# A change to a kernel

A Trainium2 kernel in Tile. Each change is traced through the code before it is run; then its result is given, and at the end why.

## The inputs

The reference program's inputs, by name, type and shape:

~~~text
x: float32 [32, 512, 64]
adj: float32 [512, 512]
L0_gnn_weight_self: float32 [64, 64]
L0_gnn_weight_neighbor: float32 [64, 64]
L0_gnn_bias: float32 [64]
L1_gnn_net_params: float32 [8192]
L2_gnn_W: float32 [64, 64]
L2_gnn_a: float32 [128]
L3_gnn_Wh: float32 [8, 64, 128]
L3_gnn_bh: float32 [8, 128]
L3_gnn_W_out: float32 [1024, 64]
L3_gnn_b_out: float32 [64]
~~~

## The kernel

This version passes the check below. Parts that the changes do not touch are left out, as marked.

~~~python
from contextlib import ExitStack
import concourse.bass as bass
import concourse.tile as tile
from concourse import mybir
from concourse.masks import make_identity
from concourse._compat import with_exitstack
F32 = mybir.dt.float32
AF = mybir.ActivationFunctionType
OP = mybir.AluOpType
AX = mybir.AxisListType
PSUM = bass.MemoryType.PSUM
P = 128
# ... lines 13 to 34 left out
):
    nc = tc.nc
    B, N, F = x.shape
    C = N // P
    H, _, D = w_heads.shape
    G = min(8, B)
    NG = B // G
    F2 = 2 * F
    Q = P // 32
    const = ctx.enter_context(tc.tile_pool(name="const", bufs=1))
    xpool = ctx.enter_context(tc.tile_pool(name="xpool", bufs=1))
    tiny = ctx.enter_context(tc.tile_pool(name="tiny", bufs=4))
    ident = const.tile([P, P], F32, name="ident")
# ... lines 48 to 52 left out
    early = ctx.enter_context(tc.tile_pool(name="early", bufs=1))
# ... lines 54 to 57 left out
    xs = [xpool.tile([P, G, C, F], F32, name=f"x{g}") for g in range(NG)]
# ... lines 59 to 85 left out
    b_out2 = const.tile([P, 1], F32, name="b_out2")
    wh_sb = const.tile([P, H, D], F32, name="wh_sb")
# ... lines 88 to 94 left out
    for g in range(1, NG):
        load_x(g, 0, G)
    wo_sb = const.tile([P, H, F], F32, name="wo_sb")
    nc.sync.dma_start(wo_sb, w_out.rearrange("(h d) f -> d h f", d=D))
    bh_raw = setup.tile([H, D], F32, name="bh_raw")
    nc.gpsimd.dma_start(bh_raw, b_heads)
    wgv = setup.tile([P, F + 1], F32, name="wgv")
    bh = const.tile([P, H], F32, name="bh")
    m2 = const.tile([P, H, F], F32, name="m2")
    bh01 = const.tile([P, H], F32, name="bh01")
    wa1 = setup.tile([P, P], F32, name="wa1")
    adj_t_ctx = ExitStack()
    adj_t_pool = adj_t_ctx.enter_context(tc.tile_pool(name="adjt", bufs=1))
# ... lines 108 to 110 left out
    BC = B * C
# ... lines 112 to 114 left out
    least_out = const.tile([P, B // 2], F32, name="least_out")
# ... lines 116 to 120 left out
    def scales():
        own = tiny.tile([P, C], F32, name="own_edge")
        for c in range(C):
            d = row_pair("d")[:, 0, :P]
            nc.vector.scalar_tensor_tensor(
                d, adj_p[:, c, c], 1.0, ident, op0=OP.mult, op1=OP.mult,
# ... lines 127 to 134 left out
        nc.vector.tensor_tensor(root_d, root_d, root, OP.add)
        nc.vector.tensor_scalar(root_d, root_d, 0.5, None, op0=OP.mult)
        ones = row_pair("ones")[:, 0, :P]
        nc.vector.memset(ones, 1.0)
        ps = acc("urow_ps", [P, N])
        for c in range(C):
            d = row_pair("d")[:, 0, :P]
            nc.vector.tensor_scalar(d, ident, root_d[:, c : c + 1], None, op0=OP.mult)
# ... lines 143 to 145 left out
        nc.scalar.copy(urow, ps)
    def judge_rows(c):
        both, t = row_pair("edge"), row_pair("t")[:, 0]
# ... lines 149 to 161 left out
        nc.vector.tensor_reduce(
            sound[:, 2 + C + c : 3 + C + c], both.rearrange("p k n -> p (k n)"), AX.X, OP.min
        )
    def halves(k):
        return slice(k * F, (k + 1) * F)
    def row_pair(name):
        return pairs_of[0].tile([P, 2, N], F32, name=name, tag="row")
    acc_of, pairs_of = [], []
    def acc(name, shape):
        return acc_of[0].tile(shape, F32, name=name, tag=acc_of[1])
    def judge():
        own = tiny.tile([P, 1], F32, name="own")
        nc.vector.tensor_reduce(own, sound, AX.X, OP.min)
        ps = acc("own_ps", [1, P])
        nc.tensor.transpose(ps, own, ident)
        nc.vector.tensor_reduce(unsound, ps, AX.X, OP.min)
        nc.vector.tensor_scalar(unsound, unsound, 0.0, None, op0=OP.is_equal)
    def order_adj():
        for c in range(C):
            (nc.vector.tensor_copy if c % 2 == 0 else nc.scalar.copy)(
                adj_p[:, c], adj_raw[:, c].rearrange("p (q k) -> p k q", k=C)
            )
    def transpose_adj(ps):
        for k in range(C):
            pt = ps.tile([P, N], F32, name="pt", tag="ps")
            for c in range(C):
                nc.tensor.transpose(pt[:, c * P : (c + 1) * P], adj_p[:, c, k, :], ident)
            nc.scalar.copy(adj_t[:, k, :], pt)
    def gat_weights():
        pw = acc("wgT_ps", [P, F2])
        nc.tensor.transpose(pw, wg2, ident)
        for k in range(2):
            nc.scalar.copy(wgv[halves(k), :F], pw[halves(k), halves(k)])
        pa = acc("wa_ps", [P, 2])
        nc.tensor.matmul(pa, lhsT=wg2, rhs=a12, start=True, stop=True)
        wa = setup.tile([P, 2], F32, name="wa")
        nc.scalar.copy(wa, pa)
# ... lines 199 to 202 left out
        pz = acc("size_ps", [P, 2])
# ... lines 204 to 208 left out
    def flow_weights():
        whT = pairs_of[0].tile([P, H, 2, F], F32, name="whT", tag="row")
        pt = acc("whT_ps", [P, H, F])
        for h in range(H):
            nc.tensor.transpose(pt[:, h], wh_sb[:F, h, :], ident[:F, :F])
        for k in range(2):
            nc.scalar.copy(whT[:, :, k], pt)
        pm = acc("m2_ps", [P, H, F])
        for h in range(H):
# ... lines 218 to 223 left out
            )
        nc.scalar.copy(m2, pm)
        pb = acc("bh_ps", [P, H])
        nc.tensor.transpose(pb, bh_raw, ident[:H, :H])
        nc.scalar.copy(bh, pb)
        nc.scalar.mul(bh01, pb, 0.01)
        nc.vector.tensor_reduce(
            least[:, BC : BC + 1], m2.rearrange("p h f -> p (h f)"), AX.X, OP.min,
            apply_absolute_value=True,
        )
    def pair_transpose(ps_pool, sb_tile, h, tag, evac, ps_tag="ps"):
        pt = ps_pool.tile([P, N], F32, name=f"{tag}_ps", tag=ps_tag)
        for c in range(C):
            nc.tensor.transpose(pt[:, c * P : (c + 1) * P], h[:, c], ident)
# ... lines 238 to 251 stand in the diff
    ones = const.tile([P, 32], F32, name="ones32")
    nc.gpsimd.memset(ones, 1.0)
    class Pair:
        def begin(self):
# ... lines 256 to 276 stand in the diff
            ps = ps_s.tile([P, 2, N], F32, name="s_ps")
            self.s_ps[r] = ps
            for k in range(2):
                nc.tensor.matmul(
                    ps[:, k], lhsT=g[halves(k), r * P : (r + 1) * P], rhs=x[halves(k), :],
                    start=True, stop=True,
                )
        def maxima(self, r):
            if r == 0:
                self.begin()
            ps = self.s_ps.pop(r)
            self.p[r] = pbuf.tile([P, 2, N], F32, name="p_att")
            for k in range(2):
                at = k * C + r
                nc.vector.tensor_tensor_reduce(
                    out=self.p[r][:, k], in0=ps[:, k], in1=flow_neg[:, r], scale=-1.0,
                    scalar=BIG, op0=OP.add, op1=OP.min, accum_out=self.top[:, at : at + 1],
                )
        def spread_out(self):
            t = tiny.tile([P, 32], F32, name="top_t")
            nc.vector.transpose(t, self.top)
            self.top_row = dram.tile([2 * C, P], F32, name="top_row")
            for q in range(Q):
                nc.sync.dma_start(
                    self.top_row[:, q * 32 : (q + 1) * 32], t[q * 32 : q * 32 + 2 * C, :]
                )
        def spread_in(self):
            self.topb = wk.tile([P, 2, N], F32, name="topb")
            nc.sync.dma_start(
                self.topb.rearrange("p k n -> p (k n)"),
                self.top_row.rearrange("(o r) p -> o (r p)", o=1).to_broadcast([P, 2 * N]),
            )
        def shift(self, r):
            nc.gpsimd.tensor_tensor(self.p[r], self.p[r], self.topb, OP.subtract)
        def exps(self, r):
            nc.scalar.activation(self.p[r], self.p[r], AF.Exp, scale=-1.0)
        def values(self, j):
            if j == 0:
                self.av = ps_v.tile([P, N], F32, name="av")
            for k in range(2):
                nc.tensor.matmul(
                    self.av[halves(k), :], lhsT=self.v(k, j), rhs=self.p[j][:, k],
                    start=(j == 0), stop=(j == C - 1),
                )
        def totals(self):
            ps = ps_m.tile([P, N], F32, name="tot_ps", tag="m")
            for j in range(C):
                for k in range(2):
                    q = (2 * k + j % 2) * 32
                    nc.tensor.matmul(
                        ps[q : q + 32, :], lhsT=ones, rhs=self.p[j][:, k],
                        start=(j < 2), stop=(j >= 2),
                    )
            self.tot = wk.tile([P, N], F32, name="tot", bufs=1)
            nc.scalar.copy(self.tot, ps)
        def totals_out(self):
            self.tot_row = dram.tile([Q, N], F32, name="tot_row")
            for q in range(Q):
                nc.sync.dma_start(self.tot_row[q : q + 1, :], self.tot[q * 32 : q * 32 + 1, :])
        def totals_in(self):
            self.parts = tiny.tile([P, 2, 2, C], F32, name="parts")
            nc.sync.dma_start(
                self.parts.rearrange("p k h r -> p (k h) r"),
                self.tot_row.rearrange("q (p r) -> p q r", r=C),
            )
        def recips(self):
            rec = tiny.tile([P, 2, C], F32, name="rec_flow")
            nc.vector.tensor_reduce(
                rec, self.parts.rearrange("p k h r -> p k r h"), AX.X, OP.add
            )
            nc.vector.reciprocal(rec, rec)
            self.rec_row = dram.tile([2, N], F32, name="rec_row")
            nc.sync.dma_start(self.rec_row.rearrange("k (p r) -> p k r", r=C), rec)
        def recips_in(self):
            self.recb = wk.tile([P, N], F32, name="recb", bufs=1)
            for k in range(2):
                nc.sync.dma_start(
                    self.recb[halves(k), :], self.rec_row[k : k + 1].to_broadcast([F, N])
                )
# ... lines 356 to 367 stand in the diff
        hx = {}
        cat = {}
# ... lines 370 to 381 stand in the diff
                for c in range(C):
                    nc.scalar.activation(
# ... lines 384 to 391 stand in the diff
                h = Heads.hn[b]
                hs = Heads.hs[b] = early.tile([P, C, 2, F], F32, name="hs3", bufs=2)
                for c in range(C):
                    nc.scalar.mul(
                        hs[:, c], h[:, c, None].to_broadcast([P, 2, F]), root_d[:, c : c + 1]
                    )
# ... lines 398 to 481 stand in the diff
                nc.tensor.transpose(ps[:, c], self.gT[:, c * P : (c + 1) * P], ident)
            self.gV = wk.tile([P, C, P], F32, name="gV", bufs=1)
            nc.scalar.copy(self.gV, ps)
# ... lines 485 to 525 stand in the diff
            n = src.shape[0]
            nc.tensor.transpose(ps[:rows, :n], src, ident[:n, :n])
            return ps[:rows, :n]
        own = tiny.tile([P, 1], F32, name="own")
        nc.vector.tensor_reduce(own, least, AX.X, OP.min)
        two = tiny.tile([1, 2], F32, name="two")
        nc.vector.tensor_reduce(two[:, 0:1], across(own, 1, "own_ps"), AX.X, OP.min)
        best = tiny.tile([B // 2, 2], F32, name="best")
        nc.vector.tensor_reduce(
            best,
            across(least_out, B // 2, "out_ps").rearrange("b (k f) -> b k f", k=2),
            AX.X, OP.max,
        )
        worst = tiny.tile([B // 2, 1], F32, name="worst")
        nc.vector.tensor_reduce(worst, best, AX.X, OP.min)
        nc.vector.tensor_reduce(
            two[:, 1:2], across(worst, 1, "worst_ps"), AX.X, OP.min
        )
        flag = tiny.tile([1, 1], F32, name="flag")
        nc.vector.tensor_reduce(flag, two, AX.X, OP.min)
        nc.vector.scalar_tensor_tensor(
# ... lines 547 to 629 stand in the diff
        tc.tile_pool(name="ln_a", bufs=3) as lnp,
        tc.tile_pool(name="h_a", bufs=6) as hap,
        tc.tile_pool(name="work_a", bufs=2) as work,
        tc.tile_pool(name="ps_a", bufs=4, space=PSUM) as ps_t,
        tc.tile_pool(name="ps_o", bufs=2, space=PSUM) as ps_o,
        tc.tile_pool(name="ps_g", bufs=2, space=PSUM) as ps_g,
    ):
        M = B // 2
        def pair_of(i):
            b = 2 * i
            return xs[b // G][:, b % G : b % G + 2]
        def centre(to, i):
            x4 = pair_of(i)
            mean = tiny.tile([P, 2, C], F32, name="mean", bufs=B // 2 + 12)
            nc.vector.tensor_reduce(mean, x4, AX.X, OP.add)
# ... lines 645 to 649 left out
        class Norm:
            def __init__(self, i):
                self.i = i
            def a(self):
                self.h = hap.tile([P, C, 2, F], F32, name="hn")
# ... lines 655 to 666 left out
        class Spread:
# ... lines 668 to 670 left out
            def add(self, n):
                nc.vector.tensor_reduce(self.var[:, len(self.norms)], n.sq, AX.X, OP.add)
                self.norms.append(n)
            def root(self):
                self.m = len(self.norms)
                if self.m:
                    self.std = tiny.tile([P, 4, 2, C], F32, name="std")
                    nc.scalar.activation(
                        self.std[:, : self.m], self.var[:, : self.m], AF.Sqrt,
                        bias=eps, scale=1.0 / F,
                    )
            def turn(self):
                if self.m:
                    rstd = tiny.tile([P, 4, 2, C], F32, name="rstd", bufs=B // 2 + 9)
# ... lines 685 to 694 left out
        def copied(p, tag):
            t = work.tile([P, N], F32, name=tag)
            nc.scalar.copy(t, p)
            return t
        def flipped(h, tag):
            return pair_transpose(
                ps_t, lambda n: work.tile([P, N], F32, name=n), h, tag, nc.scalar.copy
# ... lines 702 to 714 left out
        class Gat:
# ... lines 716 to 719 left out
            def prepare(self):
# ... lines 721 to 723 left out
                for b in range(2 * C):
                    for k in range(2):
                        nc.tensor.matmul(
                            self.wh_ps[b // C][halves(k), b % C],
                            lhsT=self.ht[halves(k), b * F : (b + 1) * F],
                            rhs=wgv[halves(k), :], start=True, stop=True,
                        )
                e1 = ps_t.tile([P, N], F32, name="e1_ps", tag="ps")
                for k in range(2):
                    nc.tensor.matmul(
                        e1[halves(k), :], lhsT=wa1[halves(k), :F], rhs=self.ht[halves(k), :],
# ... lines 735 to 738 left out
                for b in range(2):
                    e2 = self.wh_ps[b][:, :, F]
                    some = slice(b * C, (b + 1) * C)
                    nc.scalar.activation(self.v[:, some, F], e2, AF.Exp, scale=0.2)
                    nc.scalar.activation(self.q[:, some], e2, AF.Exp, scale=0.8)
                self.c = row_pair("c")[:, 0]
                nc.scalar.activation(self.c, e1, AF.Exp, scale=-0.8)
# ... lines 746 to 752 left out
            def scores(self, part):
                self.s = getattr(self, "s", []) + [row_pair("s") for b in range(C // 2)]
                for b in range(part * C, (part + 1) * C):
                    nc.vector.scalar_tensor_tensor(
                        self.s[b // 2][:, b % 2], self.c, self.q[:, b : b + 1],
                        mask_t[b // C][:, b % C], op0=OP.max, op1=OP.mult,
                    )
            def values(self, rows=range(C)):
                if 0 in rows:
                    self.acc = [
                        ps_g.tile([P, C, F + 1], F32, name="acc") for k in range(2)
                    ]
                for r in rows:
                    for b in range(2 * C):
                        for k in range(2):
                            nc.tensor.matmul(
                                self.acc[k][:, r],
                                lhsT=self.s[b // 2][halves(k), b % 2, r * P : (r + 1) * P],
                                rhs=self.v[halves(k), b],
                                start=(b == 0), stop=(b == 2 * C - 1),
                            )
# ... lines 774 to 815 left out
        def ends(i):
            po = project([(nt1b.pop(i), wl2[1])], "po1b")
            x4 = pair_of(i)
            for k in range(2):
                nc.vector.scalar_tensor_tensor(
                    x4[:, k], po[:, :, k, :], 0.0, x4[:, k], op0=OP.max, op1=OP.add
# ... lines 822 to 827 left out
        def slot(k, more):
            l0, l1 = 0 <= k < M, 0 <= k - 2 < M
            if l0:
                x2 = pair_of(k).rearrange("p k c f -> p (k c) f")
                nc.gpsimd.tensor_tensor(
                    x2, x2, bias0_b[:, None, :].to_broadcast([P, 2 * C, F]), OP.add
# ... lines 834 to 836 left out
            if k - 1 in po0:
                x4 = pair_of(k - 1)
                nc.vector.tensor_tensor(
                    x4, x4, po0.pop(k - 1).rearrange("p c k f -> p k c f"), OP.add
# ... lines 841 to 843 left out
            if n:
                n.a()
                n.square()
                some.append(n)
            if l1:
                h = n1.pop(k - 2).h
                nt1 = copied(neighbours(lambda c: h[:, c]), "nt1")
            if k - 4 in n2:
                gat[k - 4] = Gat(k - 4, n2.pop(k - 4).h)
                gat[k - 4].flip()
            u = gat.pop(k - 5, None)
            if u:
                u.scores(0)
            if k - 3 in nt1b:
                ends(k - 3)
            if l0:
                h0 = n0.pop(k).h
                ht0 = flipped(h0, "ht0")
            n = make(n2, k - 3)
            if n:
                n.a()
                n.square()
                some.append(n)
            if l0:
                nt0 = copied(neighbours(lambda c: h0[:, c]), "nt0")
            if u:
                u.scores(1)
# ... lines 871 to 875 left out
            if n:
                n.a()
                n.square()
                some.append(n)
# ... lines 880 to 882 left out
            for n in some:
                s.add(n)
            if u:
                u.values()
# ... lines 887 to 903 left out
        def fill(n):
            p = ps_t.tile([P, N], F32, name="fill_ps", tag="ps")
            for i in range(n):
                nc.tensor.matmul(p, lhsT=ident, rhs=adj_t[:, 0, :], start=True, stop=True)
        def drain():
            g2, g1, g0 = gat.pop(M - 4), Gat(M - 3, n2.pop(M - 3).h), None
            nt1b[M - 2] = copied(nt1b[M - 2], "nt1b")
            h = n1.pop(M - 1).h
            nt1 = copied(neighbours(lambda c: h[:, c]), "nt1")
            g1.flip()
            g2.scores(0)
# ... lines 915 to 918 left out
            g2.scores(1)
# ... lines 920 to 923 left out
            s.add(n)
            u = ended.pop()
            s.add(u)
            s.root()
            nt1b[M - 1] = copied(nt1b[M - 1], "nt1b")
            g2.values(range(C // 2))
# ... lines 930 to 933 left out
            g0 = Gat(M - 2, n2.pop(M - 2).h)
# ... lines 935 to 938 left out
            g2.values(range(C // 2, C))
            g1.scores(0)
            g0.flip()
            g2.read()
            g1.scores(1)
# ... lines 944 to 946 left out
            s.add(n)
            s.root()
            g1.values()
            s.turn()
            n.relu()
            last = Gat(M - 1, n2.pop(M - 1).h)
            last.flip()
            g0.weigh()
            g2.rest()
            g0.scores(0)
            g1.read()
            last.prepare()
            g0.scores(1)
            fill(6)
            g0.values()
            last.weigh()
            g1.rest()
# ... lines 964 to 971 stand in the diff
            last.values()
            g0.rest()
            s.add(g1)
            last.read()
            last.rest()
            fill(6)
            s.add(g0)
            s.add(last)
            s.root()
            s.turn()
            for n in (g2, g1, g0, last):
                flow_stats[n.i] = n.mean, n.rstd
        mask_t = [
# ... lines 985 to 987 left out
        def edges():
            for b in range(2):
                for k in range(2):
                    blocks = mask_t[b][:, k::2]
                    nc.vector.tensor_scalar(
                        blocks[halves(k)], adj_t[halves(k), b * C // 2 : (b + 1) * C // 2],
                        0.0, None, op0=OP.is_gt,
                    )
                    nc.sync.dma_start(blocks[halves(1 - k)], blocks[halves(k)])
# ... lines 997 to 1002 left out
        ):
            start()
            begun = {
                0: gat_weights,
                1: edges,
                2: masks,
                3: flow_weights,
                4: scales,
            }
            for c in range(C):
                begun[6 + 2 * c] = lambda c=c: judge_rows(c)
            begun[7 + 2 * C] = judge
            for k in range(M + 1):
                slot(k, begun.get(k))
            drain()
# ... lines 1018 to 1024 stand in the diff
    )
    ps_s = ctx.enter_context(tc.tile_pool(name="ps_s", bufs=2, space=PSUM))
    ps_m = ctx.enter_context(tc.tile_pool(name="ps_m", bufs=3, space=PSUM))
    ps_v = ctx.enter_context(tc.tile_pool(name="ps_v", bufs=1, space=PSUM))
    acc_of[:] = ps_m, "m"
    with tc.manual_schedule(
        engines={
            mybir.EngineType.PE,
            mybir.EngineType.DVE,
            mybir.EngineType.Activation,
            mybir.EngineType.Pool,
# ... lines 1036 to 1043 stand in the diff
    tc: tile.TileContext,
    x: bass.AP,
    adj: bass.AP,
    w_self: bass.AP,
    w_nbr: bass.AP,
    bias0: bass.AP,
    net_params: bass.AP,
    w_gat: bass.AP,
    a_gat: bass.AP,
    w_heads: bass.AP,
    b_heads: bass.AP,
    w_out: bass.AP,
    b_out: bass.AP,
    out: bass.AP,
):
    nc = tc.nc
    B, N, F = x.shape
    C = N // P
    H, _, D = w_heads.shape
    G = min(8, B)
    NG = B // G
    F2 = 2 * F
    const = ctx.enter_context(tc.tile_pool(name="const", bufs=1))
    xpool = ctx.enter_context(tc.tile_pool(name="xpool", bufs=1))
    tiny = ctx.enter_context(tc.tile_pool(name="tiny", bufs=4))
    adj_p = const.tile([P, C, C, P], F32, name="adj_p")
    setup_ctx = ExitStack()
    setup = setup_ctx.enter_context(tc.tile_pool(name="setup", bufs=1))
    adj_raw = setup.tile([P, C, N], F32, name="adj_raw")
    nc.sync.dma_start(adj_raw, adj.rearrange("(p c) m -> p c m", c=C))
    xs = []
    for g in range(NG):
        xg = xpool.tile([P, G, C, F], F32, name=f"x{g}")
        eng = nc.scalar if g % 2 == 0 else nc.sync
        eng.dma_start(xg, x[g * G : (g + 1) * G].rearrange("b (p c) f -> p b c f", c=C))
        xs.append(xg)
# ... lines 1080 to 1101 left out
    wh_sb = const.tile([P, H, D], F32, name="wh_sb")
    for k in range(2):
# ... lines 1104 to 1106 left out
        nc.gpsimd.dma_start(wh_sb[rows], w_heads.rearrange("h f d -> f h d"))
    wo_sb = const.tile([P, H, F], F32, name="wo_sb")
    nc.gpsimd.dma_start(wo_sb, w_out.rearrange("(h d) f -> d h f", d=D))
    bh_raw = setup.tile([H, D], F32, name="bh_raw")
    nc.gpsimd.dma_start(bh_raw, b_heads)
    ident = const.tile([P, P], F32, name="ident")
    make_identity(nc, ident)
# ... lines 1114 to 1121 left out
    bh = const.tile([P, H], F32, name="bh")
    adj_t_ctx = ExitStack()
    adj_t_pool = adj_t_ctx.enter_context(tc.tile_pool(name="adjt", bufs=1))
    adj_t = adj_t_pool.tile([P, C, N], F32, name="adj_t")
    with tc.tile_pool(name="ps_setup", bufs=2, space=PSUM) as ps:
        for k in range(C):
            pt = ps.tile([P, N], F32, name="pt")
            for c in range(C):
                nc.tensor.transpose(pt[:, c * P : (c + 1) * P], adj_p[:, c, k, :], ident)
            nc.vector.tensor_copy(adj_t[:, k, :], pt)
        pw = ps.tile([P, N], F32, name="pt")
        nc.tensor.transpose(pw[:, :P], wg2, ident)
        nc.vector.tensor_copy(wgT2, pw[:, :P])
        pb = ps.tile([P, N], F32, name="pt")
        nc.tensor.transpose(pb[:, :H], bh_raw, ident[:H, :H])
        nc.vector.tensor_copy(bh, pb[:, :H])
    def stats(pool, g):
        xg = xs[g]
        nb = G * C
        x3 = xg.rearrange("p b c f -> p (b c) f")
        mean = tiny.tile([P, nb], F32, name="mean", bufs=NG + 1)
        nc.vector.tensor_reduce(mean, x3, AX.X, OP.add)
# ... lines 1144 to 1150 left out
        nc.vector.tensor_reduce(var, sq, AX.X, OP.add)
        std = tiny.tile([P, nb], F32, name="std")
        nc.scalar.activation(std, var, AF.Sqrt, bias=eps, scale=1.0 / F)
# ... lines 1154 to 1156 left out
    def norm(pool, g, j, st):
        mean, rstd = st
        h = pool.tile([P, C, 2, F], F32, name="hn")
        for k in range(2):
            b = 2 * j + k
            cols = slice(b * C, (b + 1) * C)
            nc.vector.tensor_tensor(
                h[:, :, k, :], xs[g][:, b],
# ... lines 1165 to 1171 left out
    def pair_transpose(ps_pool, sb_pool, h, tag, evac):
        pt = ps_pool.tile([P, N], F32, name=f"{tag}_ps", tag="ps")
        for c in range(C):
            nc.tensor.transpose(pt[:, c * P : (c + 1) * P], h[:, c], ident)
        t = sb_pool.tile([P, N], F32, name=tag)
        evac(t, pt)
        return t
    gat_stats = []
    with (
        tc.tile_pool(name="ln_a", bufs=2) as lnp,
        tc.tile_pool(name="h_a", bufs=G // 2 + 2) as hap,
        tc.tile_pool(name="work_a", bufs=3) as wk,
        tc.tile_pool(name="ps_a", bufs=4, space=PSUM) as ps_t,
        tc.tile_pool(name="ps_o", bufs=4, space=PSUM) as ps_o,
    ):
        def neighbours(lhs, tag):
            p = ps_t.tile([P, N], F32, name=f"{tag}_ps", tag="ps")
# ... lines 1189 to 1207 left out
        for g in range(NG):
            xg = xs[g]
            st = stats(lnp, g)
            hs = [norm(hap, g, j, st) for j in range(G // 2)]
# ... lines 1212 to 1244 left out
    wk = ctx.enter_context(tc.tile_pool(name="work_b", bufs=2))
    ps_s = ctx.enter_context(tc.tile_pool(name="ps_s", bufs=2, space=PSUM))
    ps_t = ctx.enter_context(tc.tile_pool(name="ps_t", bufs=2, space=PSUM))
# ... lines 1248 to 1258 left out
    class Unit:
# ... lines 1260 to 1264 left out
        def exp(self, r, logits, sign):
            nc.scalar.activation(
# ... lines 1267 to 1269 left out
                bias=self.negmax[:, r : r + 1],
                scale=sign,
                accum_out=self.sum[:, r : r + 1],
            )
        def normalize(self):
            rec = tiny.tile([P, C], F32, name="rec")
            nc.vector.reciprocal(rec, self.sum)
            for r in range(C):
                nc.gpsimd.tensor_scalar(
                    self.p[:, r, :], self.p[:, r, :], rec[:, r : r + 1], 1.0,
                    op0=OP.mult, op1=OP.mult,
                )
        def transpose(self, j):
            if j == 0:
                self.pt = soft.tile([P, C, N], F32, name="pt_att")
            ps = ps_t.tile([P, N], F32, name="pt_ps")
            for r in range(C):
                nc.tensor.transpose(
                    ps[:, r * P : (r + 1) * P], self.p[:, r, j * P : (j + 1) * P], ident
                )
            nc.scalar.copy(self.pt[:, j, :], ps)
        def values(self, j):
            if self.wide:
                if j == 0:
                    self.av = ps_v.tile([P, N], F32, name="av", tag="av")
                nc.tensor.matmul(
                    self.av, lhsT=self.v(j), rhs=self.pt[:, j, :],
                    start=(j == 0), stop=(j == C - 1),
                )
            elif j == C - 1:
                self.av = ps_v.tile([P, C, F], F32, name="av_n", tag="av")
                for c in range(C):
                    for k in range(C):
                        nc.tensor.matmul(
                            self.av[:, c, :],
                            lhsT=self.pt[:, k, c * P : (c + 1) * P],
                            rhs=self.v(k),
                            start=(k == 0),
                            stop=(k == C - 1),
                        )
            if j == C - 1:
                self.end()
    def flow_rows(u, r, lhsT, rhs):
        ps = ps_s.tile([P, N], F32, name="s_ps")
        nc.tensor.matmul(ps, lhsT=lhsT, rhs=rhs, start=True, stop=True)
# ... lines 1315 to 1324 left out
    class Gat(Unit):
        pair = {}
# ... lines 1327 to 1383 left out
    class Head(Unit):
        wide = True
        cat = {}
        hx = {}
        def __init__(self, b, h):
            self.b, self.h = b, h
        def prep(self):
            b, h = self.b, self.h
            k = b % 2
            if h == 0:
                if k == 0:
                    hn = norm(wk, b // G, (b % G) // 2, flow_stats[b // G])
                    Head.hx[b // 2] = pair_transpose(
                        ps_p, wk, hn, "hx", nc.vector.tensor_copy
# ... lines 1398 to 1400 left out
            hx = Head.hx[b // 2][rows, :]
# ... lines 1402 to 1419 left out
        def end(self):
            o = wk.tile([P, N], F32, name="o_att")
            nc.scalar.activation(o, self.av, AF.Identity, bias=bh[:, self.h : self.h + 1])
            cat = wk.tile([P, N], F32, name="cat", bufs=H + 5)
            nc.vector.scalar_tensor_tensor(cat, o, 0.01, o, op0=OP.mult, op1=OP.max)
            Head.cat[self.b].append(cat)
    class Out(Unit):
        def __init__(self, b):
            self.b = b
        def prep(self):
            cat = Head.cat[self.b]
            pt = ps_p.tile([F, N], F32, name="g_ps", tag="ps")
# ... lines 1432 to 1435 left out
            self.gT = wk.tile([F, N], F32, name="gT")
# ... lines 1437 to 1458 left out
    def run(units):
        units = units + [None] * 3
# ... lines 1461 to 1476 left out
    with tc.tile_pool(name="ln_c", bufs=1) as lnp:
# ... lines 1478 to 1486 left out
def gnn_stack_kernel(tc: tile.TileContext, *args: bass.AP):
    nc = tc.nc
    with tc.tile_pool(name="flag", bufs=1) as pool:
# ... lines 1490 to 1500 left out
def kernel(**inputs):
# ... lines 1502 to 1507 left out
    arrays, args = {}, []
    for name in _INS:
        a = _np.ascontiguousarray(inputs[name])
        arrays[f"in_{name}_dram"] = a
        args.append(
            nc.dram_tensor(
# ... lines 1514 to 1517 left out
    args.append(nc.dram_tensor("out_0_dram", shape, _mybir.dt.float32, kind="ExternalOutput").ap())
# ... lines 1519 to 1522 left out
~~~

## The check

Each version is built for the chip and then run in the instruction-level simulator with its race detector on. The run must end, and the outputs must be finite and agree with the reference within bounds. A version can fail by a data race, a semaphore race, a deadlock, NaN or inf, wrong values, a read of memory that it has not written, or a refusal by the build. The simulator fills memory that was never written with NaN and refuses most reads of bytes that still belong to an earlier tile. Tile gives a tile its slot at its first write; tiles of one tag take their slots in the order in which the code first writes them, while other ready work may be reordered; a deadlock over slots is found when the kernel is built.

## Change 1, to the kernel above

~~~diff
--- before.py
+++ after.py
@@ -238,14 +238,8 @@
         t = sb_tile(tag)
         evac(t, pt)
         return t
-    SUB = 7
-    EX = SUB + 1
-    TOT = EX + C
-    INV = TOT + 3
-    VA = TOT + 2
-    END = VA + C - 1
-    LATE = 6
-    ROOM = END // C + 2
+    LATE = 5
+    ROOM = 6
     tops = [const.tile([P, 32], F32, name=f"top{i}") for i in range(2)]
     for t in tops:
         nc.gpsimd.memset(t, 0.0)
@@ -256,21 +250,29 @@
             self.p = {}
             self.top = tops[0]
             tops.append(tops.pop(0))
-        def prep_pe(self, step):
+        def features(self, step):
             pass
-        def prep_late(self, step):
+        def make_hx(self):
+            pass
+        def make_g(self):
+            pass
+        def make_gs(self):
             pass
         def make_v(self):
             pass
-        def make_gs(self):
+        def y_pe(self):
             pass
-        def leads(self, off):
-            return False
-        def row_halves(self, off):
+        def y_act(self):
             pass
-        def end_pe(self, step):
+        def y_dve(self):
             pass
-        def end_late(self, step):
+        def back(self):
+            pass
+        def back_dve(self):
+            pass
+        def back_pool(self):
+            pass
+        def store(self):
             pass
         def scores(self, r):
             g, x = self.terms()
@@ -356,12 +358,6 @@
         def normalize(self):
             self.o = wk.tile([P, N], F32, name="o_att")
             nc.vector.tensor_tensor(self.o, self.av, self.recb, OP.mult)
-        def back_pe(self, t):
-            self.back_ps = ps_m.tile([P, C, 2, F], F32, name="back_ps", tag="m")
-            for c in range(C):
-                nc.tensor.transpose(
-                    self.back_ps[:, c], t[:, c * P : (c + 1) * P], ident
-                )
     class Heads(Pair):
         hn = {}
         hs = {}
@@ -370,12 +366,12 @@
         def __init__(self, b, i):
             self.b, self.i = b, i
             self.s_ps = {}
-        def prep_late(self, step):
+        def features(self, step):
             b = self.b
-            if self.i or not -4 <= step <= -2:
+            if self.i:
                 return
             mean, rstd = (t[:, b % 2] for t in flow_stats[b // 2])
-            if step == -4:
+            if step == 0:
                 less = tiny.tile([P, C], F32, name="less")
                 nc.scalar.mul(less, mean, -1.0)
                 h = Heads.hn[b] = early.tile([P, C, F], F32, name="hn3", bufs=3)
@@ -384,8 +380,6 @@
                         h[:, c], xs[b // G][:, b % G, c], AF.Relu, bias=less[:, c : c + 1],
                         scale=1.0,
                     )
-            elif step == -3:
-                h = Heads.hn[b]
                 for c in range(C):
                     nc.scalar.mul(h[:, c], h[:, c], rstd[:, c : c + 1])
             else:
@@ -398,84 +392,77 @@
                 nc.vector.tensor_reduce(
                     least[:, b * C : (b + 1) * C], h, AX.X, OP.max
                 )
-        def prep_pe(self, step):
-            b, i = self.b, self.i
-            if step == -1 and i == 0:
-                Heads.hx[b] = pair_transpose(
+        def make_hx(self):
+            if self.i == 0:
+                Heads.hx[self.b] = pair_transpose(
                     acc_of[0], lambda n: early.tile([P, N], F32, name=n, bufs=2),
-                    Heads.hs.pop(b), "hx", nc.scalar.copy, acc_of[1],
-                )
-        def leads(self, off):
-            return off == END + 1 or off == -C and self.i % 2 == 0
-        def row_halves(self, off):
-            b, i = self.b, self.i
-            if off == -C:
-                pss = [acc("g_ps", [P, N]) for k in range(2)]
-                for k in range(2):
-                    u = self.pair[k]
-                    u.x = Heads.hx[b]
-                    u.hnv = Heads.hn[b]
-                    nc.tensor.matmul(
-                        pss[k],
-                        lhsT=m2[halves(k), 2 * u.i : 2 * u.i + 2, :].rearrange(
-                            "p h f -> p (h f)"
-                        ),
-                        rhs=u.x[halves(k), :],
-                        start=True,
-                        stop=True,
-                    )
-                for k in range(2):
-                    u = self.pair[k]
-                    u.g = early.tile([P, N], F32, name="g", bufs=3)
-                    nc.scalar.copy(u.g, pss[k])
-            else:
-                pss = []
-                for k in range(2):
-                    h = 2 * i + k
-                    ps = ps_m.tile([P, N], F32, name="y_ps", tag="m")
-                    nc.tensor.matmul(
-                        ps, lhsT=wh_sb[halves(k), h, :], rhs=self.o[halves(k), :],
-                        start=True, stop=True,
-                    )
-                    pss.append(ps)
-                self.y = pss
-                self.cat = row_pair("cat")
-                for k in range(2):
-                    h = 2 * i + k
-                    nc.scalar.activation(
-                        self.cat[:, k], pss[k], AF.Identity, bias=bh01[:, h : h + 1], scale=0.01
-                    )
-                    Heads.cat[b, h] = self.cat[:, k]
+                    Heads.hs.pop(self.b), "hx", nc.scalar.copy, acc_of[1],
+                )
+        def make_g(self):
+            if self.i % 2:
+                return
+            b = self.b
+            pss = [acc("g_ps", [P, N]) for k in range(2)]
+            for k in range(2):
+                u = self.pair[k]
+                u.x = Heads.hx[b]
+                u.hnv = Heads.hn[b]
+                nc.tensor.matmul(
+                    pss[k],
+                    lhsT=m2[halves(k), 2 * u.i : 2 * u.i + 2, :].rearrange(
+                        "p h f -> p (h f)"
+                    ),
+                    rhs=u.x[halves(k), :],
+                    start=True,
+                    stop=True,
+                )
+            for k in range(2):
+                u = self.pair[k]
+                u.g = early.tile([P, N], F32, name="g", bufs=3)
+                nc.scalar.copy(u.g, pss[k])
+        def y_pe(self):
+            self.y = []
+            for k in range(2):
+                ps = ps_m.tile([P, N], F32, name="y_ps", tag="m")
+                nc.tensor.matmul(
+                    ps, lhsT=wh_sb[halves(k), 2 * self.i + k, :], rhs=self.o[halves(k), :],
+                    start=True, stop=True,
+                )
+                self.y.append(ps)
+        def y_act(self):
+            self.cat = row_pair("cat")
+            for k in range(2):
+                h = 2 * self.i + k
+                nc.scalar.activation(
+                    self.cat[:, k], self.y[k], AF.Identity, bias=bh01[:, h : h + 1], scale=0.01
+                )
+                Heads.cat[self.b, h] = self.cat[:, k]
+        def y_dve(self):
+            for k in range(2):
+                h = 2 * self.i + k
+                nc.vector.scalar_tensor_tensor(
+                    self.cat[:, k], self.y[k], bh[:, h : h + 1], self.cat[:, k],
+                    op0=OP.add, op1=OP.max,
+                )
         def terms(self):
             return self.g, self.x
         def v(self, k, j):
             return self.hnv[:, j, :]
-        def end_late(self, step):
-            if step == 1:
-                for k in range(2):
-                    h = 2 * self.i + k
-                    nc.vector.scalar_tensor_tensor(
-                        self.cat[:, k], self.y[k], bh[:, h : h + 1], self.cat[:, k],
-                        op0=OP.add, op1=OP.max,
-                    )
     class Out(Pair):
         def __init__(self, b):
             self.b = b
             self.s_ps = {}
-        def product(self, off):
-            b = self.b
-            h = off + 2 * C + 4
+        def product(self, h):
             if h == 0:
                 self.gps = ps_m.tile([P, N], F32, name="gT_ps", tag="m")
-            if 0 <= h < H:
-                for k in range(2):
-                    nc.tensor.matmul(
-                        self.gps[halves(k), :], lhsT=wo_sb[:, h, :],
-                        rhs=Heads.cat[b + k, h], start=(h == 0), stop=(h == H - 1),
-                    )
-            if h == H - 1:
-                self.gT = wk.tile([P, N], F32, name="gT", bufs=LATE + 1)
-                nc.scalar.copy(self.gT, self.gps)
+            for k in range(2):
+                nc.tensor.matmul(
+                    self.gps[halves(k), :], lhsT=wo_sb[:, h, :],
+                    rhs=Heads.cat[self.b + k, h], start=(h == 0), stop=(h == H - 1),
+                )
+        def keep_product(self):
+            self.gT = wk.tile([P, N], F32, name="gT", bufs=LATE + 1)
+            nc.scalar.copy(self.gT, self.gps)
         def make_v(self):
             ps = ps_m.tile([P, C, P], F32, name="gV_ps", tag="m")
             for c in range(C):
@@ -485,41 +472,40 @@
         def make_gs(self):
             self.gs = wk.tile([P, N], F32, name="gs", bufs=1)
             nc.gpsimd.tensor_tensor(self.gs, self.gT, urow, OP.mult)
-        def prep_late(self, step):
-            if step == 2:
-                nc.vector.tensor_reduce(
-                    least_out[:, self.b // 2 : self.b // 2 + 1], self.gT, AX.X, OP.min,
-                    apply_absolute_value=True,
-                )
+            nc.vector.tensor_reduce(
+                least_out[:, self.b // 2 : self.b // 2 + 1], self.gT, AX.X, OP.min,
+                apply_absolute_value=True,
+            )
         def terms(self):
             return self.gs, self.gs
         def v(self, k, j):
             return self.gV[:, j, halves(k)]
-        def end_pe(self, step):
-            if step == 1:
-                nc.scalar.activation(self.o, self.o, AF.Identity, bias=b_out2, scale=1.0)
-            elif step == 2:
-                self.back_pe(self.o)
-                self.y = row_pair("y")
-                self.w = self.y[:, 1].rearrange("p (c k f) -> p c k f", k=2, c=C)
-                nc.scalar.activation(
-                    self.w, self.back_ps, AF.Copy, bias=-1.0, scale=0.01
-                )
-        def end_late(self, step):
-            if step == 0 and self.b == B - 2:
-                any_zero()
-            elif step == 2:
-                y = self.y[:, 0].rearrange("p (c k f) -> p c k f", k=2, c=C)
-                nc.vector.scalar_tensor_tensor(
-                    y, self.back_ps, -1.0, self.w, op0=OP.add, op1=OP.max
-                )
-                for k in range(2):
-                    nc.gpsimd.tensor_tensor(
-                        y[:, :, k], y[:, :, k], xs[self.b // G][:, self.b % G + k], OP.add
-                    )
-                    nc.sync.dma_start(
-                        out[self.b + k].rearrange("(p c) f -> p c f", c=C), y[:, :, k]
-                    )
+        def y_act(self):
+            nc.scalar.activation(self.o, self.o, AF.Identity, bias=b_out2, scale=1.0)
+        def back(self):
+            self.ps = ps_m.tile([P, C, 2, F], F32, name="back_ps", tag="m")
+            for c in range(C):
+                nc.tensor.transpose(self.ps[:, c], self.o[:, c * P : (c + 1) * P], ident)
+            y = row_pair("y")
+            self.y, self.w = (
+                y[:, k].rearrange("p (c k f) -> p c k f", k=2, c=C) for k in range(2)
+            )
+            nc.scalar.activation(self.w, self.ps, AF.Copy, bias=-1.0, scale=0.01)
+        def back_dve(self):
+            nc.vector.scalar_tensor_tensor(
+                self.y, self.ps, -1.0, self.w, op0=OP.add, op1=OP.max
+            )
+        def back_pool(self):
+            for k in range(2):
+                nc.gpsimd.tensor_tensor(
+                    self.y[:, :, k], self.y[:, :, k],
+                    xs[self.b // G][:, self.b % G + k], OP.add,
+                )
+        def store(self):
+            for k in range(2):
+                nc.sync.dma_start(
+                    out[self.b + k].rearrange("(p c) f -> p c f", c=C), self.y[:, :, k]
+                )
     def any_zero():
         def across(src, rows, name):
             ps = ps_m.tile([P, P], F32, name=name, tag="m")
@@ -547,83 +533,80 @@
             again, flag, 0.0, unsound, op0=OP.is_equal, op1=OP.max
         )
     def planned(units, products):
-        units = units + [None] * ROOM
-        def at(k, off, span=C):
-            for u in range(len(units)):
-                if units[u] and 0 <= k - u * C - off < span:
-                    yield units[u], k - u * C - off
-        def led_in(k):
-            for u, j in at(k, -3 * C, 3 * C + END + 5):
-                if u.leads(j - 3 * C):
-                    yield u, j - 3 * C
-        def slot(k):
-            for u, r in at(k, -1):
-                u.scores(r)
-            for u, r in at(k, SUB):
-                u.shift(r)
-            for u, j in at(k, -3, 1):
-                u.make_gs()
-            for u, r in at(k, EX):
-                u.exps(r)
-            for u, off in list(led_in(k)):
-                u.row_halves(off)
-            for u, j in at(k, TOT, 1):
-                u.totals()
-            for u, j in at(k, VA):
-                u.values(j)
-            for u, j in at(k, VA - 1, 1):
-                u.make_v()
-            for n, u in products:
-                u.product(k - n * C)
-            for u, j in at(k, -3 * C, 3 * C):
-                u.prep_pe(j - 2 * C)
-            for u, j in at(k, END, 5):
-                u.end_pe(j)
-            for u, j in at(k, C, 1):
-                u.spread_in()
-            for u, j in at(k, TOT + 1, 1):
-                u.totals_out()
-            for u, j in at(k, TOT + 2, 1):
-                u.totals_in()
-            for u, j in at(k, INV + 1, 1):
-                u.recips_in()
-            for u, r in at(k, 0):
-                u.maxima(r)
-            for u, j in at(k, C - 1, 1):
-                u.spread_out()
-            for u, j in at(k, INV, 1):
-                u.recips()
-            for u, j in at(k, END, 1):
-                u.normalize()
-            for u, j in at(k, END, 5):
-                u.end_late(j)
-            for u, j in at(k, -3 * C, 3 * C):
-                u.prep_late(j - 2 * C)
-        return slot
+        class Nothing:
+            def __getattr__(self, name):
+                return lambda *args: None
+        nothing = Nothing()
+        def period(t):
+            def unit(lag):
+                return units[t - lag] if 0 <= t - lag < len(units) else nothing
+            now, ahead = unit(0), unit(-1)
+            for r in range(2):
+                now.scores(r)
+            unit(4).y_pe()
+            unit(2).shift(2)
+            unit(2).exps(2)
+            unit(4).y_act()
+            unit(2).shift(3)
+            unit(2).exps(3)
+            unit(3).totals_out()
+            unit(1).spread_in()
+            unit(3).totals_in()
+            for r in range(2):
+                now.maxima(r)
+            unit(4).y_dve()
+            unit(3).recips()
+            unit(3).recips_in()
+            unit(5).back_pool()
+            unit(5).store()
+            for j in range(C):
+                unit(3).values(j)
+            for u, h in products.get(t, ()):
+                u.product(h)
+                if h == H - 1:
+                    u.keep_product()
+                    u.make_gs()
+            ahead.make_g()
+            unit(-2).make_hx()
+            unit(2).make_v()
+            unit(4).back()
+            for r in range(2):
+                unit(1).shift(r)
+                unit(1).exps(r)
+            for r in range(2, C):
+                now.scores(r)
+            for r in range(2, C):
+                now.maxima(r)
+            now.spread_out()
+            unit(4).back_dve()
+            unit(3).normalize()
+            unit(2).totals()
+            unit(-3).features(0)
+            unit(-3).features(1)
+            if t == len(units) + 1:
+                any_zero()
+        return period
     flow = []
     due = []
-    products = []
+    products = {}
     late = []
     for b in range(B):
         heads = [Heads(b, i) for i in range(H // 2)]
+        if b % 2 == 1:
+            out_unit = Out(b - 1)
         for i, u in enumerate(heads):
             u.pair = heads[i // 2 * 2 : i // 2 * 2 + 2]
+            if b % 2 == 1:
+                products[len(flow) + 4] = [(out_unit, 2 * i), (out_unit, 2 * i + 1)]
             flow.append(u)
             if due and len(flow) >= due[0][0]:
-                out_unit = Out(due.pop(0)[1])
-                products.append((len(flow), out_unit))
-                if out_unit.b < B - 2 - 2 * LATE:
-                    flow.append(out_unit)
-                else:
-                    late.append(out_unit)
+                v = due.pop(0)[1]
+                (flow if v.b < B - 2 - 2 * LATE else late).append(v)
         if b % 2 == 1:
-            due.append((len(flow) + LATE, b - 1))
-    due.pop()
-    last = Out(B - 2)
-    flow += late
-    products.append((len(flow), last))
-    flow.append(last)
-    flow_slot = planned(flow, products)
+            due.append((len(flow) + LATE, out_unit))
+    flow += late + [due.pop()[1]]
+    assert not due and len(late) == LATE
+    flow_period = planned(flow, products)
     flow_stats = [None] * (B // 2)
     with (
         tc.tile_pool(name="pairs_a", bufs=H + 3) as pairs,
@@ -964,8 +947,8 @@
             last.scores(0)
             s = Spread()
             s.add(g2)
-            for i in range(-3 * C, -1):
-                flow_slot(i)
+            for i in range(-3, 0):
+                flow_period(i)
             g0.read()
             last.scores(1)
             fill(3)
@@ -1018,7 +1001,7 @@
     adj_t_ctx.close()
     setup_ctx.close()
     pairs_of[:] = [ctx.enter_context(tc.tile_pool(name="pairs_b", bufs=H + 1))]
-    pbuf = ctx.enter_context(tc.tile_pool(name="pbuf", bufs=4 * C - 1))
+    pbuf = ctx.enter_context(tc.tile_pool(name="pbuf", bufs=4 * C - 2))
     wk = ctx.enter_context(tc.tile_pool(name="work_b", bufs=2))
     dram = ctx.enter_context(
         tc.tile_pool(name="dram", bufs=4, space=bass.MemoryType.DRAM)
@@ -1036,8 +1019,8 @@
             mybir.EngineType.SP,
         }
     ):
-        for k in range(-1, (len(flow) + ROOM) * C):
-            flow_slot(k)
+        for k in range(len(flow) + ROOM):
+            flow_period(k)
 @with_exitstack
 def general_form(
     ctx: ExitStack,
~~~

### Trace

1. The hunks, in diff order.
   - Constants: `SUB`, `EX`, `TOT`, `INV`, `VA` and `END` go. `LATE` goes from 6 to 5 and `ROOM` becomes 6.
   - `Pair`: hooks are renamed to no-ops, and `back_pe` goes.
   - `Heads`: `features`, `make_hx`, `make_g`, `y_pe`, `y_act` and `y_dve` replace the step-driven methods. They touch `hn3`, `hs3`, `hx`, `g`, PSUM tag "m" and the tile `cat` of tag "row".
   - `Out`: `product(h)`, `keep_product`, `make_gs` with the `least_out` reduce, `y_act`, `back*` and `store`. They touch `gT`, `gs`, `gV` and `y`.
   - `planned`: one `period(t)` replaces `slot(k)`.
   - Flow building: `products` becomes a dict, and `late` holds five `Out` units, appended to `flow` with the last behind them.
   - Drain: periods -3 to -1.
   - `pbuf` goes from 4C-1 to 4C-2, and the main loop runs in periods.

2. Shapes. `halves(k)` over 128 partitions gives F = 64. `transpose_adj` puts C blocks of P columns in one [P, N] bank, and N = 512 gives C = 4. `m2_ps` [P, H, F] must fit one 2 KiB bank, so H ≤ 8. Pairs of units need H/2 even. H = 8 is taken below, so each batch has four `Heads` units.

3. Does `pbuf` with 14 slots suffice? `maxima` writes `p_att` first. At `now.maxima(0..1)` in period t, units t-1, t-2 and t-3 hold 12 tiles, and two more make 14. Then `unit(3).values(j)` is the last reader of unit t-3 and frees four. On PE it stands before `now.scores(2)`, so `maxima(2)` gets a slot. The count 4C-2 is exact and closes.

4. PSUM. `ps_s` is 2 x 2 banks, `ps_m` 3 and `ps_v` 1, which makes 8. `scores(0)` and `scores(1)` fill `ps_s`, and `maxima(0..1)` empties it before `scores(2)`. `av` is written by `unit(3).values` and freed by `unit(3).normalize()` in the same period.
   For tag "m", `gT_ps` stays open over four periods, so two slots remain. `y_ps` takes both. `y_act` and `y_dve` free them, and `y_dve` waits only for `maxima(0..1)`, whose scores are ahead on PE. Then `g_ps` takes two, and ACT copies free them. `hx`, `gV` and `back_ps` follow. `back_dve` frees `back_ps` after `maxima(3)`, whose scores do not use tag "m". `tot_ps` uses the other slot. No cycle appears here.

5. Accumulation in `gT_ps`: does another group clear its bits during the four periods? The Trainium skill's PSUM page says `first_mm` clears one bank over the quadrants written. The tile has its own bank, and the two `halves(k)` outputs lie in different quadrants, each with `start=(h == 0)`. This closes.

6. `Heads` data. For a batch whose first unit has index f, `features` runs at f-3, `make_hx` at f-2 and `make_g` at f-1. `hn3` is last read by `values` at f+6. The next batches claim it at f+1, f+5 and f+9 at the earliest, so three slots hold. `hx` is claimed at f-2, and at f+2 and f+6 at the earliest, and last read at f+3, so two hold.
   For `g`, `make_g` at f+1 writes two while only unit f+1 still reads one, which makes three. `hn` is normalised before `features(1)` reads it. In the drain, t = -3, -2, -1 run exactly features, hx and g of unit 0; the other calls do nothing. This closes.

7. Products. The key is `len(flow) + 4` taken before the append, which is the period of that odd unit's `y_pe`, `y_act` and `y_dve`. All three stand above the product loop, so `Heads.cat[b+k, h]` is written. At most 4 + 1 `cat` tiles plus a `y` are live against H + 1 = 9 row slots. This closes.

8. Softmax row traffic. `topb` has two slots. Unit t-1's tile is written at `unit(1).spread_in()` and last read by `unit(2).shift(3)` one period later, before that period's `spread_in`. `tot`, written at the end of t by `unit(2).totals()`, is read by `unit(3).totals_out()` in t+1. `recb` comes from `recips_in` and is consumed by `normalize` in the same period. `o_att` is read by `y_pe` or `back` in the next period, and two slots hold. This closes.

9. `Out` placed inside the flow. Let the odd batch's last unit be at index q. `gT` is kept at T = q+4, and `due` is q+1+5, so the `Out` has index q+6. Its `gs` is written at q+4 and last read by `now.scores(3)` at q+6. The next pair ends at about q+9, so the next `gs` write is near q+13. One slot suffices there.

10. `Out` placed in `late`. The test is `v.b < B - 2 - 2 * LATE`, so b = B-12, B-10, B-8, B-6 and B-4 go to `late` and B-2 follows. `assert ... len(late) == LATE` requires those five, so they exist in any run that gets that far. `flow += late + [due.pop()[1]]` puts their scores after every `Heads` unit.
   When is `gs` written? In `period`:
   `if h == H - 1: u.keep_product(); u.make_gs()`.
   That is the product period T for late units too, not a period near their own scores. The removed code was `for u, j in at(k, -3, 1): u.make_gs()`, tied to the unit's place in the flow.

11. Slots of `gs`: `self.gs = wk.tile([P, N], F32, name="gs", bufs=1)`. Follow two late units.
    - Out(B-12) writes `gs` at T1 = q+4. Its readers are `terms()` in `scores(0..3)`, run when it is `now`, in the tail.
    - Out(B-10) calls `make_gs` at T1+8 or so. All `Heads` units of B-8 to B-1 still have to start before the tail.
    - Its `nc.gpsimd.tensor_tensor(self.gs, self.gT, urow, OP.mult)` is the first write of the second `gs` tile and needs the only slot. That slot is released only after PE's late `scores` of Out(B-12).

12. Can those scores go ahead of the waiting Pool write? The main loop is in `tc.manual_schedule` with PE, DVE, Activation, Pool and SP listed. Behind the blocked write on Pool stand `unit(1).shift(r)` of the same period and all later ones. `exps`, `totals` and `values` depend on `shift`, and `values` frees `p_att`. With 14 slots, `maxima` stalls within about a period, `ps_s` fills, and PE never reaches the tail. The cycle is: Pool `gs` write → slot release → PE scores of Out(B-12) → `maxima` and `values` of earlier units → Pool `shift` → Pool `gs` write. It holds whatever the timing.

13. Could `gT` cover this? `gT` has `LATE + 1` = 6 slots for the six tail units, which is enough, but `scores` reads `self.gs, self.gs`. The deeper `gT` buffer does not help `gs`.

14. Remaining places. `gV` has one slot and is made at lag 2 by `make_v`, next to its `values` at lag 3. That is safe, because the next `make_v` comes after `values` in period order. `any_zero()` runs at `len(units) + 1`, after every `least_out` column. The new operands are legal: Pool touches only SBUF, and ACT and DVE read PSUM. Space falls in `pbuf` and `gT`.

15. Weighing. Every other tag closes by count. The one-slot `gs` tag is claimed by a second late `Out` while the first one's readers are still behind it. This is certain on every schedule and is met when slots are assigned, before any value is computed. The forecast is a deadlock over slots found by the build.

Verdict before the run: it deadlocks (chance of passing: 4 in 100).

### Result

The version deadlocked.

~~~text
DeadlockException: Deadlock detected!
Tile gs_14712 (needed by I-14713, InstTensorTensor from kernel.py::474) is waiting for a slot of tag 'gs' (without tag= or offset=, a tile's tag is its name) of pool 'work_b' (bufs=1); all of that tag's slots are held by gs_13914.
If the tiles on a line above must be live at the same time, raise bufs= for their tag or give some of them another tag.
  line 1502, in kernel: with _tile.TileContext(nc) as tc:
~~~

## Trying a fix

Steps 10 to 12 found this fault: `gs_14712` is the `gs` tile that the waiting Pool write I-14713 needs, and `gs_13914` holds the only slot (`bufs=1`) of `work_b`. The repair must write `gs` one period before its unit's scores, as the flow order allows.

~~~diff
--- before.py
+++ after.py
@@ -566,5 +566,4 @@
                 if h == H - 1:
                     u.keep_product()
-                    u.make_gs()
             ahead.make_g()
             unit(-2).make_hx()
@@ -579,4 +578,5 @@
                 now.maxima(r)
             now.spread_out()
+            ahead.make_gs()
             unit(4).back_dve()
             unit(3).normalize()
~~~

For consecutive late units, `ahead.make_gs()` follows `now.scores(3)`, the last reader of the previous `gs`, so one slot serves. The tightest product, that of B-2, is kept at L+3 for L units before the tail; its `gs` comes at L+4 and its scores at L+5. `gT` needs six slots and has six. `least_out` is complete before `any_zero`. The remaining risk is a fault in the tail that the deadlock hid. Chance of passing: 85 in 100.

The patched version passed the check.

The run passed, which confirms the cause and shows that one `gs` slot serves when the call is moved; it was not run on a chip. The patch cures the fault for the check and gives up only making `gs` and its `least_out` column with the product. "`gT` needs six slots and has six": at most five are live, since at L+3 the `gT` of B-12 has already been read by `make_v` at L+2. "The repair must write `gs` one period before" is too strict: the message also names raising `bufs=` for the tag.

## Why change 1 failed

The deciding rule comes from the check's text and the code: a tag's slot is taken at the tile's first write and is reused only after the holder's last reader. In the passing kernel `gs` also had `bufs=1`, but `for u, j in at(k, -3, 1): u.make_gs()` tied the write to the unit's own place in the flow.

On a chip. The build stops while the instructions are being ordered, so no program exists and nothing reaches a chip.

The trace in hindsight. Steps 10 to 12 decided it. Step 4, "stays open over four periods": where an `Out` is inserted after the odd batch's first unit, the span is five, for example 16, 18, 19, 20; step 5 repeats it. Step 4's "waits only for `maxima(0..1)`" leaves out `y_act`: `y_dve` also reads the `cat` that `y_act` writes. In such a batch step 6's "last read by `values` at f+6" is f+7, and for `hx` f+3 is f+4; the slots still hold. Step 11, "All `Heads` units of B-8 to B-1 still have to start": at T1+8 = q+12 the four units of B-8, at q+9 to q+12, have started; B-7 to B-1 remain. Step 12, "With 14 slots, `maxima` stalls": PE stops first at `unit(2).totals()` of the next period, when 10 `p_att` tiles are held. ACT waits at `unit(1).exps(0)` of the blocked period, so the next period's `y_act` does not run, and DVE waits at `y_dve`, ahead of `maxima(2)`. H = 8 was assumed in step 2. The failure alone did not settle the other tags; the patched version, which leaves their slot counts as they were, passed.

To carry over. When a reschedule moves a tile's first write from the consumer's place in the order to the producer's, count the tiles of that tag live between write and last read, especially for units that are deferred to the tail, and compare with `bufs`. A count above `bufs` is by itself only a wait; it is a deadlock where the holder's last use cannot run until the waiting write has run. In the passing kernel the `gs` write of a late unit stands one `slot(k)` before `scores(3)` of the late unit in front of it, and that wait ends.
